# A change to a kernel

A Trainium2 kernel in raw Bass. Each change is traced through the code before it is run; then its result is given, and at the end why.

## The inputs

The reference program's inputs, by name, type and shape:

~~~text
x: float32 [8, 56, 256]
ctx_2048: float32 [8, 1500, 256]
mask_BxS2_bk0: bool [8, 1500]
L0_ffn_router_w: float32 [8, 256]
L0_ffn_down_w: float32 [8, 16, 256]
L0_ffn_up_w: float32 [8, 256, 16]
L1_ffn_router_w: float32 [16, 256]
L1_ffn_w_gate: float32 [16, 256, 176]
L1_ffn_w_up: float32 [16, 256, 176]
L1_ffn_w_down: float32 [16, 176, 256]
L1_ffn_sh_gate: float32 [256, 704]
L1_ffn_sh_up: float32 [256, 704]
L1_ffn_sh_down: float32 [704, 256]
L1_ffn_sh_gate_w: float32 [256, 1]
L2_xattn_Wq: float32 [256, 256]
L2_xattn_bq: float32 [256]
L2_xattn_Wkv: float32 [256, 512]
L2_xattn_bkv: float32 [512]
L2_xattn_Wp: float32 [256, 256]
L2_xattn_bp: float32 [256]
L2_ffn_router_w: float32 [8, 256]
L2_ffn_w1: float32 [8, 256, 64]
L2_ffn_w2: float32 [8, 64, 256]
L2_ffn_w3: float32 [8, 256, 64]
L3_xattn_wq: float32 [256, 2048]
L3_xattn_wk: float32 [256, 512]
L3_xattn_wv: float32 [256, 512]
L3_xattn_wo: float32 [2048, 256]
L3_xattn_wk_ctx: float32 [256, 512]
L3_xattn_wv_ctx: float32 [256, 512]
L3_xattn_q_norm_w: float32 [128]
L3_xattn_k_norm_w: float32 [128]
L3_ffn_gate_w: float32 [256, 16]
L3_ffn_w1: float32 [16, 256, 128]
L3_ffn_w2: float32 [16, 128, 256]
L3_ffn_w3: float32 [16, 256, 128]
L3_ffn_ws1: float32 [256, 256]
L3_ffn_ws2: float32 [256, 256]
L3_ffn_ws3: float32 [256, 256]
~~~

## The kernel

This version passes the check below. Parts that the changes do not touch are left out, as marked.

~~~python
from contextlib import ExitStack
import numpy as np
import concourse.bass as bass
from concourse import mybir
F32 = mybir.dt.float32
F32R = mybir.dt.float32r
BF16 = mybir.dt.bfloat16
FP16 = mybir.dt.float16
U8 = mybir.dt.uint8
U16 = mybir.dt.uint16
ALU = mybir.AluOpType
ACT = mybir.ActivationFunctionType
AX = mybir.AxisListType
B, S, D = 8, 56, 256
M = 1500
KC = D // 128
SLOT = 64
NT = B * SLOT // 128
TOK = NT * 128
CH = 125
NCH = M // CH
NB = 3
# ... lines 23 to 26 left out
class Signal:
    def __init__(self, sem):
        self.sem, self.base = sem, 0
    def at(self, n):
        return self.base + n
    def close(self, n):
        self.base += n
class Chain:
    def __init__(self, sem):
        self.sem, self.n = sem, 0
    def link(self, eng, ins):
        self.n = self.n + 1
        ins.then_inc(self.sem, 1)
        eng.wait_ge(self.sem, self.n)
class Core:
    pass
def signal(core, name):
    if name not in core.signals:
        core.signals[name] = Signal(core.ctx.enter_context(core.nc.semaphore(name)))
    return core.signals[name]
def open_core(nc, ctx, dram):
    core = Core()
    core.nc, core.ctx, core.dram, core.signals = nc, ctx, dram, {}
    def sb(name, shape, dt):
        return ctx.enter_context(nc.sbuf_tensor(name, shape, dt))
    core.x = sb("x_tok", [128, NT, D], F32)
    core.hn = sb("h_tok", [128, NT, D], F32)
    core.hT = sb("h_dim", [128, KC, TOK], F32)
    core.ident = sb("ident", [128, 128], F32)
    core.ident_b = sb("ident_b", [128, 128], BF16)
    core.halfneg = sb("halfneg", [128, 32], F32)
    core.pick = sb("pick", [128, 2], F32)
    core.dve = Chain(ctx.enter_context(nc.semaphore("dve_step")))
# ... lines 60 to 66 stand in the diff
            sp.dma_start(core.cT[:, k, b * M:(b + 1) * M],
                         core.dram["ctxT"][k * 128:(k + 1) * 128, b * M:(b + 1) * M]).then_inc(core.cT_loaded[t], 16)
def stage_start(core):
    nc, dram = core.nc, core.dram
    loaded = signal(core, "loaded")
    zeroed = signal(core, "zeroed")
    with nc.Block() as block:
        @block.sync
        def _(sp):
            sp.wait_ge(zeroed.sem, zeroed.at(1))
            for b in range(B):
                p = SLOT * (b % 2)
                sp.dma_start(core.x[p:p + S, b // 2, :], dram["x"][b]).then_inc(loaded.sem, 16)
            sp.dma_start(core.ident[:, :], dram["ident"]).then_inc(loaded.sem, 16)
            sp.dma_start(core.pick[:, :], dram["pick"]).then_inc(loaded.sem, 16)
            load_context(core, sp, 0)
            sp.wait_ge(loaded.sem, loaded.at(16 * (B + 2)))
        @block.vector
        def _(dve):
            dve.memset(core.x[:, :, :], 0.0).then_inc(zeroed.sem, 1)
            dve.memset(core.halfneg[:, :], -0.5).then_inc(zeroed.sem, 1)
            dve.wait_ge(loaded.sem, loaded.at(16 * (B + 2)))
# ... lines 89 to 95 stand in the diff
    with ExitStack() as st:
        stats = st.enter_context(nc.sbuf_tensor(f"ln_stats{normed.base}", [128, NT, 6], F32))
        mv = st.enter_context(nc.sbuf_tensor(f"ln_mv{normed.base}", [128, NT, 2], F32))
        ve = st.enter_context(nc.sbuf_tensor(f"ln_ve{normed.base}", [128, NT], F32))
# ... lines 100 to 109 stand in the diff
                last = dve.bn_stats(stats[:, t, :], core.x[:, t, :])
            core.dve.link(dve, last)
            for t in range(NT):
                last = dve.bn_aggr(mv[:, t, :], stats[:, t, :])
            core.dve.link(dve, last)
            dve.tensor_scalar(ve[:, :], mv[:, :, 1], EPS, None, ALU.add).then_inc(var_ready.sem, 1)
            dve.wait_ge(rstd_ready.sem, rstd_ready.at(1))
            for t in range(NT):
                dve.tensor_scalar(core.hn[:, t, :], core.x[:, t, :], mv[:, t, 0:1], rstd[:, t:t + 1],
                                  ALU.subtract, ALU.mult).then_inc(normed.sem, 1)
            dve.wait_ge(turned.sem, turned.at(1))
            dve.tensor_copy(core.hT[:, 0, :], ps[:, 0, :]).then_inc(hT_ready.sem, 1)
        @block.gpsimd
        def _(pool):
            pool.wait_ge(var_ready.sem, var_ready.at(1))
            pool.tensor_tensor(rstd[:, :], ve[:, :], core.halfneg[:, 0:NT], ALU.pow).then_inc(rstd_ready.sem, 1)
        @block.tensor
        def _(pe):
            for k in range(KC):
                for t in range(NT):
                    pe.wait_ge(normed.sem, normed.at(t + 1))
                    last = pe.transpose(ps[:, k, t * 128:(t + 1) * 128], core.hn[:, t, k * 128:(k + 1) * 128],
                                        core.ident[:, :])
                last.then_inc(turned.sem, 1)
        @block.scalar
        def _(act):
            act.wait_ge(turned.sem, turned.at(2))
            act.activation(core.hT[:, 1, :], ps[:, 1, :], ACT.Copy).then_inc(hT_ready.sem, 1)
    var_ready.close(1); rstd_ready.close(1); normed.close(NT); turned.close(KC); hT_ready.close(2)
def stage_memory_attention(core, first):
    nc, dram = core.nc, core.dram
    tag = "m0" if first else "m1"
    sig = {n: signal(core, n) for n in (
        "ctx_loaded", "ctxT_loaded", "mask_loaded", "mask_ready", "ma_scored", "ma_max", "ma_exp",
        "ma_turned", "ma_probs_dve", "ma_probs_act", "ma_read", "ma_added")}
    with ExitStack() as st:
# ... lines 146 to 160 left out
        block = st.enter_context(nc.Block())
        scale = float(D) ** -0.5
        W = M // NB
        @block.sync
# ... lines 165 to 170 stand in the diff
                src = dram["ctx"][b].rearrange("(n p c) d -> p n (c d)", n=NB, p=CH)
                dst = cN[:, b % 4, :, :].rearrange("p (n c) d -> p n (c d)", n=NB)
                for p in (slice(0, LONG), slice(LONG, CH)):
                    sp.dma_start(dst[p], src[p]).then_inc(core.cN_loaded[b % 4].sem, 16)
                if first and b in (1, 3):
                    load_context(core, sp, 2 + b // 2)
# ... lines 177 to 202 left out
        def _(act):
            for t in range(NT):
                act.wait_ge(sig["ma_max"].sem, sig["ma_max"].at(t + 1))
                if t >= 2:
                    act.wait_ge(sig["ma_turned"].sem, sig["ma_turned"].at(NB * (t - 1)))
                act.activation(probs[:, t % 2, :].rearrange("q (n c p) -> q n c p", n=NB, p=CH),
                               ps[:, t % 2, :, 0:W].rearrange("q n (p c) -> q n c p", p=CH),
                               ACT.Exp, bias=nmax[:, t:t + 1], scale=scale,
                               accum_out=zsum[:, t:t + 1]).then_inc(sig["ma_exp"].sem, 1)
                act.wait_ge(sig["ma_turned"].sem, sig["ma_turned"].at(NB * t + 2))
                if t >= 1:
                    act.wait_ge(sig["ma_read"].sem, sig["ma_read"].at(t))
                act.activation(probsT[:, 4:8, :], ps[0:CH, t % 2, 1, :].rearrange("p (c q) -> p c q", q=128),
                               ACT.Copy).then_inc(sig["ma_probs_act"].sem, 1)
# ... lines 217 to 283 left out
def stage_experts(core, tag, experts, top, chunks, gated, weighing, low=False, shared=None):
    nc, dram = core.nc, core.dram
    E = experts
    ER = E + (shared == "sigmoid")
    G = E + (shared is not None)
# ... lines 289 to 292 left out
    sig = {n: signal(core, n) for n in names}
    wsig = [signal(core, f"ex_weights_loaded{j}") for j in range(RING)]
    with ExitStack() as st:
        def sb(name, shape, dt):
            return st.enter_context(nc.sbuf_tensor(tag + name, shape, dt))
# ... lines 298 to 310 left out
        parts = sb("parts", [128, NT, 3, G], BF16)
# ... lines 312 to 318 left out
        if not low:
            hTp = sb("hTp", [128, 2, KC, TOK], F32R)
            wp = sb("wp", [128, 2, 2, HID], F32R)
        if low:
            hTb = sb("hTb", [128, KC, TOK], BF16)
            wb = sb("wb", [128, 2, 2 * KC * 128 + D], BF16)
# ... lines 325 to 332 stand in the diff
        @block.sync
        def _(sp):
            sp.dma_start(rw[:, :, :], dram[tag + "router"]).then_inc(sig["ex_router_loaded"].sem, 16)
            sp.dma_start(tri[:, :, :], dram[f"tri{E}"]).then_inc(sig["ex_router_loaded"].sem, 16)
            for c in range(chunks):
                if c >= RING:
                    sp.wait_ge(sig["ex_down"].sem, sig["ex_down"].at(c - RING + 1))
                load = wsig[c % RING]
                sp.dma_start(w[:, c % RING, :], dram[tag + "w"][c]).then_inc(load.sem, 16)
                sp.dma_start(rep[:, c % RING, :].bitcast(U16), dram[tag + "rep"][:, c * 128:(c + 1) * 128]).then_inc(load.sem, 16)
        def loaded(eng, c):
            eng.wait_ge(wsig[c % RING].sem, wsig[c % RING].at(32 * (c // RING + 1)))
        @block.vector
        def _(dve):
            link = lambda ins: core.dve.link(dve, ins)
            if low:
                dve.tensor_copy(hTb[:, :, :], core.hT[:, :, :]).then_inc(sig["ex_consts"].sem, 1)
# ... lines 350 to 355 left out
            dve.memset(a[:, :, :], 0.0).then_inc(sig["ex_consts"].sem, 1)
# ... lines 357 to 359 left out
                   .then_inc(sig["ex_consts"].sem, 1)
# ... lines 361 to 398 left out
            dve.tensor_copy(rest[:, :, :], gates[:, :, :]).then_inc(sig["ex_parts"].sem, 1)
            dve.wait_ge(sig["ex_gatesT"].sem, sig["ex_gatesT"].at(1))
            dve.tensor_copy(gT[:, :], gps).then_inc(sig["ex_gates"].sem, 1)
            for c in range(chunks):
# ... lines 403 to 413 left out
                src = hid if gated else sg
# ... lines 415 to 421 left out
        def _(act):
# ... lines 423 to 433 left out
            if shared == "sigmoid":
                act.activation(es1[:, :, :], sh[:, :, E:ER], ACT.Exp).then_inc(sig["ex_exp"].sem, 1)
            for c in range(chunks):
# ... lines 437 to 439 left out
                act.activation(sg[:, c % 2, :], psw[:, c % 2, 0, 0:B * S], ACT.Silu).then_inc(sig["ex_silu"].sem, 1)
                w_hi(c + 2)
        @block.tensor
        def _(pe):
            pe.wait_ge(sig["ex_router_loaded"].sem, sig["ex_router_loaded"].at(32))
            for t in range(NT):
                for k in range(KC):
# ... lines 447 to 462 stand in the diff
                    pe.wait_ge(sig["ex_cast"].sem, sig["ex_cast"].at(c + 1))
                else:
                    pe.wait_ge(sig["ex_lo"].sem, sig["ex_lo"].at(c + 1))
                for n in range(2 if gated else 1):
                    passes = [(k, x, y) for k in range(KC) for x, y in (PASSES[:1] if low else PASSES)]
                    for k, x, y in passes:
                        at = (n * KC + k) * 128
# ... lines 470 to 477 stand in the diff
                for t in range(NT):
# ... lines 479 to 488 stand in the diff
                 ("ex_gates", 1), ("ex_consts", 2), ("ex_hi", chunks * (not low)), ("ex_lo", chunks * (not low)),
                 ("ex_h_hi", 1 - low), ("ex_cast", chunks * low), ("ex_hidden", chunks),
                 ("ex_silu", chunks), ("ex_used", 1), ("ex_act", chunks), ("ex_down", chunks),
                 ("ex_router_loaded", 32)):
        sig[n].close(k)
# ... lines 494 to 498 left out
    e, _, i, s = EXPERTS[tag]
# ... lines 500 to 504 left out
TQ = B * S
# ... lines 506 to 517 left out
SLOTS = (0, 1, 2)
# ... lines 519 to 523 left out
def stage_keys(core):
    nc, dram = core.nc, core.dram
# ... lines 526 to 528 left out
    sig = {n: signal(core, n) for n in names}
# ... lines 530 to 532 left out
    with ExitStack() as st:
        sb = lambda n, s, d: st.enter_context(nc.sbuf_tensor("kv_" + n, s, d))
# ... lines 535 to 551 left out
        pt = st.enter_context(nc.psum_tensor("kv_pt", [128, 2, KC, 512], F32))
        queries = Queries(core, st)
        block = st.enter_context(nc.Block())
# ... lines 555 to 608 left out
            dve.wait_ge(sig["lin_w"].sem, sig["lin_w"].at(32))
# ... lines 610 to 644 left out
        def _(pool):
            def context_lo(q):
                if q < NG:
                    pool.wait_ge(sig["kv_c_hi"].sem, sig["kv_c_hi"].at(q + 1))
                    pool.tensor_tensor(cp[:, q % 2, 1, :, :], core.cT[:, :, q * QC * CH:(q + 1) * QC * CH],
                                       cp[:, q % 2, 0, :, :].bitcast(F32), ALU.subtract).then_inc(sig["kv_c_lo"].sem, 1)
            context_lo(0)
            context_lo(1)
            for q in range(NG):
                context_lo(q + 2)
                pool.wait_ge(sig["kv_scaled"].sem, sig["kv_scaled"].at(q + 1))
                if q >= 2:
                    pool.wait_ge(sig["kv_quantised"].sem, sig["kv_quantised"].at(q - 1))
                scale = spread(rs[:, q % 2, :].rearrange("p (c n) -> p c n", c=QC), 3, HD2)
                pool.tensor_tensor(k16[:, q % 2, :].rearrange("p (c n d) -> p c n d", c=QC, d=HD2),
                                   kv[:, q % 2, :, 0:D].rearrange("p c (n d) -> p c n d", d=HD2), scale, ALU.mult)\
                    .then_inc(sig["kv_rounded"].sem, 1)
# ... lines 662 to 666 left out
                        act.wait_ge(sig["made"].sem, sig["made"].at(QC * (q - 1)))
# ... lines 668 to 673 left out
                act.wait_ge(sig["made"].sem, sig["made"].at(n + 1))
# ... lines 675 to 694 left out
            pe.wait_ge(sig["lin_w"].sem, sig["lin_w"].at(32))
# ... lines 696 to 707 left out
                      .then_inc(sig["made"].sem, 1)
# ... lines 709 to 738 left out
    link = lambda ins: core.dve.link(eng, ins)
# ... lines 740 to 752 left out
    at = SLOT * (h % 2)
# ... lines 754 to 758 left out
class Queries:
    def __init__(self, core, st):
        self.core = core
        nc = core.nc
        names = ("q_w", "q_bias", "q_made", "q_ready", "q_turned", "q_copied", "q_stored")
        self.sig = {n: signal(core, n) for n in names}
        sb = lambda n, s, d: st.enter_context(nc.sbuf_tensor("q_" + n, s, d))
# ... lines 766 to 777 left out
        core, sig = self.core, self.sig
# ... lines 779 to 781 left out
        core, sig = self.core, self.sig
# ... lines 783 to 789 left out
        core, sig = self.core, self.sig
# ... lines 791 to 793 left out
    def made(self, pe):
        core, sig = self.core, self.sig
# ... lines 796 to 803 left out
        core, sig, q = self.core, self.sig, self.q
        link = lambda ins: core.dve.link(dve, ins)
# ... lines 806 to 816 left out
        core, sig = self.core, self.sig
# ... lines 818 to 824 left out
        sig = self.sig
# ... lines 826 to 830 left out
    def close(self):
        for n, k in (("q_w", 32), ("q_bias", 1), ("q_made", 1), ("q_ready", 1), ("q_turned", 1),
                     ("q_copied", 1), ("q_stored", 32)):
            self.sig[n].close(k)
# ... lines 835 to 845 left out
def stage_quantised_attention(core):
    nc, dram = core.nc, core.dram
    names = ("qa_scored", "qa_maxed", "qa_final", "qa_scored2", "qa_exped", "qa_rounded", "qa_pv", "qa_evac",
             "qa_const", "qa_minus", "qa_vmax", "qa_vscale", "qa_vready", "qa_svrow", "qa_wp")
    sem = {n: core.ctx.enter_context(nc.semaphore(n)) for n in names}
    aux, vload, stored, gathered = ([core.ctx.enter_context(nc.semaphore(f"qa_{n}{j}")) for j in range(2)]
                                    for n in ("aux", "vload", "stored", "gathered"))
    VC = NC2 // VPART
# ... lines 854 to 859 left out
    with ExitStack() as st:
        sb = lambda n, s, d: st.enter_context(nc.sbuf_tensor("qa_" + n, s, d))
# ... lines 862 to 875 left out
        pa = st.enter_context(nc.psum_tensor("qa_pa", [128, 3, 512], F32))
        pb = st.enter_context(nc.psum_tensor("qa_pb", [128, 4, 512], F32))
        pv = st.enter_context(nc.psum_tensor("qa_pv", [128, 512], F32))
        block = st.enter_context(nc.Block())
        def wait(eng, name, value):
            if value > 0:
                eng.wait_ge(sem[name], value)
# ... lines 883 to 968 left out
        def _(pool):
# ... lines 970 to 972 left out
            def values(pair, part):
# ... lines 974 to 978 left out
                src = vst[0:CH, j, at:at + VC, :].rearrange("p c (e d) -> p c e d", d=HD2)
# ... lines 980 to 1081 left out
        def _(dve):
# ... lines 1083 to 1100 left out
            for n, (kind, h, t, col) in enumerate(units):
# ... lines 1102 to 1109 left out
                else:
                    src = pa[0:1, SLOTS[n % 3], 0:TQ]
# ... lines 1112 to 1149 left out
def stage_project(core):
    nc = core.nc
    made, added = signal(core, "made"), signal(core, "pj_added")
    with ExitStack() as st:
        ps = st.enter_context(nc.psum_tensor("pj_ps", [128, NT, 512], F32))
        block = st.enter_context(nc.Block())
        @block.tensor
        def _(pe):
            for t in range(NT):
                for k in range(KC):
                    pe.matmul(ps[:, t, 0:D], core.oT[:, k, t * 128:(t + 1) * 128], core.wp[:, k, :], start=(k == 0),
                              stop=False)
                pe.matmul(ps[:, t, 0:D], core.ones_p[:, :], core.bp_3[:, :], start=False, stop=True).then_inc(made.sem, 1)
        @block.vector
        def _(dve):
            for t in range(NT):
                dve.wait_ge(made.sem, made.at(t + 1))
                dve.tensor_tensor(core.x[:, t, :], ps[:, t, 0:D], core.x[:, t, :], ALU.add).then_inc(added.sem, 1)
    made.close(NT); added.close(NT)
HG, KG, HDG = 16, 4, 128
HALF = HDG // 2
QW, KW = HG * HDG, KG * HDG
PAIR = 2 * S
CB = NCH // 4
NB = 3
BANK = NCH * CH // NB
UNITS = HG // 2
RMS_EPS = 1e-6
def stage_grouped_inputs(core):
    nc, dram = core.nc, core.dram
    names = ("lin_w", "ahead", "gi_tables", "made", "copied", "gi_v_made", "squared", "var_ready", "rstd_ready", "normed",
             "gi_rotated", "turned", "gi_out", "gi_v_out", "stored_once")
    sig = {n: signal(core, n) for n in names}
    HA = HG + KG
    with ExitStack() as st:
        sb = lambda n, s, d: st.enter_context(nc.sbuf_tensor("gi_" + n, s, d))
# ... lines 1186 to 1190 left out
        raw = sb("raw", [128, 2, HA, HDG], F32)
        var = sb("var", [128, HA], F32)
        rstd = sb("rstd", [128, HA], F32)
        n_ = sb("n", [128, HA, 2, HALF], F32)
# ... lines 1195 to 1200 stand in the diff
        block = st.enter_context(nc.Block())
        kinds = ((0, 0, HG), (1, HG, HA))
        @block.sync
# ... lines 1204 to 1209 stand in the diff
                    sp.dma_start(dram["v_self"][2 * t + j], v[SLOT * j:SLOT * j + S, t, :])\
                      .then_inc(sig["stored_once"].sem, 16)
            sp.wait_ge(sig["stored_once"].sem, sig["stored_once"].at(16 * 2 * NT))
# ... lines 1213 to 1226 left out
                last.then_inc(sig["made"].sem, 1)
# ... lines 1228 to 1236 left out
                pe.wait_ge(sig["gi_rotated"].sem, sig["gi_rotated"].at(t + 1))
# ... lines 1238 to 1240 left out
                        pe.wait_ge(sig["gi_out"].sem, sig["gi_out"].at(n - 1))
# ... lines 1242 to 1247 left out
        def _(act):
            def square(t):
                act.wait_ge(sig["made"].sem, sig["made"].at(t + 1))
                if t >= 2:
                    act.wait_ge(sig["normed"].sem, sig["normed"].at(t - 1))
                act.activation(raw[:, t % 2, :, :], ps[:, :, :], ACT.Copy).then_inc(sig["copied"].sem, 1)
                if t >= 1:
                    act.wait_ge(sig["var_ready"].sem, sig["var_ready"].at(t))
                act.wait_ge(sig["copied"].sem, sig["copied"].at(t + 1))
# ... lines 1257 to 1262 stand in the diff
                    square(t + 1)
                for c in range(HA // 4):
                    n = t * (HA // 4) + c
                    act.wait_ge(sig["turned"].sem, sig["turned"].at(n + 1))
                    for j in range(2):
                        src = pt[:, n % 2, :].rearrange("p (h b s) -> p b h s", h=4, b=2)[:, j, :, 0:S]
                        dst = core.qT[:, 2 * t + j, 4 * c:4 * c + 4, :] if c < HG // 4 else core.kT[:, 2 * t + j, :, :]
                        ins = act.activation(dst, src, ACT.Copy)
                    ins.then_inc(sig["gi_out"].sem, 1)
        @block.gpsimd
        def _(pool):
            for t in range(NT):
                pool.wait_ge(sig["var_ready"].sem, sig["var_ready"].at(t + 1))
                pool.tensor_tensor(rstd[:, :], var[:, :], core.halfneg[:, 0:HA], ALU.pow)\
                    .then_inc(sig["rstd_ready"].sem, 1)
        @block.vector
        def _(dve):
            link = lambda ins: core.dve.link(dve, ins)
            dve.wait_ge(sig["lin_w"].sem, sig["lin_w"].at(32))
            for i in range(2):
                for f in range(2):
                    for a in range(2):
                        ins = dve.tensor_tensor(by[:, i, f, a, :], norm_w[:, i, a * HALF:(a + 1) * HALF],
# ... lines 1286 to 1299 stand in the diff
                    for a in range(2):
                        ins = dve.tensor_tensor(r[:, lo:hi, a, :], n_[:, lo:hi, a, :],
                                                spread(by[:, i, 0, a, :], 1, hi - lo), ALU.mult)
# ... lines 1303 to 1311 stand in the diff
                 ("gi_out", steps), ("gi_v_out", NT), ("stored_once", 16 * 2 * NT)):
# ... lines 1313 to 1331 stand in the diff
        V = sb("V", [CH, NCH + 1, KW], F32)
        ss = sb("ss", [CH, 2, KG], F32)
        rstd = sb("rstd", [CH, 2, KG], F32)
        kn = sb("kn", [CH, 3, KG, HDG + 1], F32)
# ... lines 1336 to 1352 left out
        block = st.enter_context(nc.Block())
# ... lines 1354 to 1356 left out
        def wait(eng, name, value):
            if not (isinstance(value, int) and value <= 0):
                eng.wait_ge(sem[name], value)
# ... lines 1360 to 1371 left out
            return core.qT[:, bass.ds(b, 1), :, :].rearrange("p o h s -> p (o h) s")
        def own_in(b):
# ... lines 1374 to 1385 stand in the diff
                                 src[bass.ds(b, 1), :, :, n * CB * CH:(n + 1) * CB * CH].rearrange("o p k m -> (o p) k m"))\
                      .then_inc(sem[f"ga_ct{n % 2}"], 16)
                wait(sp, "ga_pv", KG * b)
                sp.dma_start(V[0:S, NCH, :], dram["v_self"][bass.ds(b, 1)].rearrange("o s n -> (o s) n"))\
                  .then_inc(sem["ga_vself"], 16)
            run(sp, body)
        @block.gpsimd
        def _(pool):
            def k_lo(b, c):
                wait(pool, "ga_k_hi", NCH * b + c + 1)
                pool.tensor_tensor(keys_at(1, c), kf[:, c % 2, :, :], keys_at(0, c), ALU.subtract)\
                    .then_inc(sem["ga_k_lo"], 1)
            def body(b, last_batch):
                for c in range(NCH):
                    wait(pool, "ga_summed", NCH * b + c + 1)
                    pool.tensor_tensor(rstd[:, c % 2, :], ss[:, c % 2, :], core.halfneg[0:CH, 0:KG], ALU.pow)\
                        .then_inc(sem["ga_rstd"], 1)
                    if c >= 2:
                        k_lo(b, c - 2)
                k_lo(b, NCH - 2)
                k_lo(b, NCH - 1)
# ... lines 1407 to 1414 stand in the diff
                if i == 1:
                    if c < 2:
                        wait(pe, "ga_probs_dve", 2 * (UNITS * b - 2 + c) + 2)
                    wait(pe, "ga_v_out", n - 1)
                else:
# ... lines 1420 to 1423 left out
                    wait(pe, "ga_normed", n - 2)
# ... lines 1425 to 1430 left out
                last.then_inc(sem[("ga_made", "ga_v_made")[i]], 1)
            def turn_keys(b, c):
                wait(pe, "ga_normed", NCH * b + c + 1)
                wait(pe, "ga_k_out", NCH * b + c - 1)
                if c < 2:
                    wait(pe, "ga_probs_act", UNITS * b - 1 + c)
                for h in range(KG):
                    last = pe.transpose(ps[:, c % 2, 2, h * 128:h * 128 + CH], kn[:, c % 3, h, 0:HDG],
                                        core.ident[0:CH, 0:CH])
                last.then_inc(sem["ga_turned_k"], 1)
            def pair_of_heads(x, u):
# ... lines 1442 to 1447 stand in the diff
                    wait(pe, "ga_exped", 2 * UNITS * b)
                for u in range(first, first + count, 4):
                    n = min(4, first + count - u)
# ... lines 1451 to 1501 left out
            def body(b, last_batch):
                first, second = range(6), range(6, NCH + 1)
# ... lines 1504 to 1537 left out
                products(b, KG - 1, first)
                products(b, KG - 1, second)
# ... lines 1540 to 1555 stand in the diff
                   .then_inc(sem["ga_ct_lo"], 1)
            def k_out(b, c):
                wait(dve, "ga_turned_k", NCH * b + c + 1)
                wait(dve, "ga_k_lo", NCH * b + c - 1)
                dve.tensor_scalar(kf[:, c % 2, :, :],
                                  ps[:, c % 2, 2, :].rearrange("p (h n) -> p h n", h=KG)[:, :, 0:CH],
                                  kw[:, :], None, ALU.mult).then_inc(sem["ga_k_out"], 1)
            def own_top(b, first, count):
                wait(dve, "ga_own_scored", 2 * b + 1 + int(first > 0))
# ... lines 1565 to 1578 left out
            def scaled(b, u):
                m = UNITS * b + u
                wait(dve, "ga_exped", 2 * m + 2)
                dve.tensor_reduce(zs[:, u % 2:u % 2 + 1], z[:, u % 2, :], AX.X, ALU.add).then_inc(sem["ga_rz"], 1)
# ... lines 1583 to 1585 left out
                wait(dve, "ga_own_turned", KG * b + u // 2 - 1)
                dve.tensor_scalar(own_probs[:, u % 4, :], own_e[:, u % 2, :], rz[:, u % 2:u % 2 + 1], None, ALU.mult)
# ... lines 1588 to 1595 stand in the diff
                        wait(dve, "ga_own_hi", 2 * (b + 1))
                        dve.tensor_tensor(qb[:, 1, :, :], queries(b), qb[:, 0, :, :], ALU.subtract)\
                           .then_inc(sem["ga_own"], 1)
                        dve.tensor_tensor(Ko[:, 1, :, :], own_in(b), Ko[:, 0, :, :], ALU.subtract).then_inc(sem["ga_own"], 1)
                    if c % CB == 1 and c // CB < 3:
                        ct_lo(b, c // CB + 1)
                    wait(dve, "ga_squared", n + 1)
                    dve.tensor_reduce(ss[:, c % 2, :], sq[:, c % 3, :, :], AX.X, ALU.add).then_inc(sem["ga_summed"], 1)
                    if c >= 2:
                        k_out(b, c - 2)
                    wait(dve, "ga_rstd", n + 1)
                    dve.tensor_tensor(kn[:, c % 3, :, 0:HDG], k_bank(c).rearrange("p (h d) -> p h d", h=KG),
                                      spread(rstd[:, c % 2, :], 2, HDG), ALU.mult).then_inc(sem["ga_normed"], 1)
# ... lines 1609 to 1631 left out
        def _(act):
# ... lines 1633 to 1641 left out
            def ct_hi(b, n):
                wait(act, f"ga_ct{n % 2}", 16 * (2 * b + n // 2 + 1))
                wait(act, "ga_v_made", NCH * b + CB * (n - 1))
                act.activation(ctp[:, n % 2, 0, :, :], ct[:, n % 2, :, :], ACT.Copy).then_inc(sem["ga_ct_hi"], 1)
            def k_hi(b, c):
                wait(act, "ga_k_out", NCH * b + c + 1)
                act.activation(keys_at(0, c), kf[:, c % 2, :, :], ACT.Copy).then_inc(sem["ga_k_hi"], 1)
            def square(b, c):
                n = NCH * b + c
                wait(act, "ga_made", n + 1)
                wait(act, "ga_turned_k", n - 2)
                act.activation(sq[:, c % 3, :, 0:HDG], k_bank(c).rearrange("p (h d) -> p h d", h=KG),
                               ACT.Square).then_inc(sem["ga_squared"], 1)
            def v_out(b, c):
                wait(act, "ga_v_made", NCH * b + c + 1)
                if c == 0:
# ... lines 1658 to 1665 stand in the diff
                        act.activation(qb[:, 0, :, :], queries(b), ACT.Copy).then_inc(sem["ga_own_hi"], 1)
                        act.activation(Ko[:, 0, :, :], own_in(b), ACT.Copy).then_inc(sem["ga_own_hi"], 1)
                    if c % CB == 1 and c // CB < 3:
                        ct_hi(b, c // CB + 1)
# ... lines 1670 to 1680 left out
                for u in range(UNITS):
# ... lines 1682 to 1697 left out
                    def out_of(k):
# ... lines 1699 to 1701 left out
                        act.activation(core.qT[:, bass.ds(b, 1), 4 * k:4 * k + 4, :].rearrange("p o h s -> p (o h) s"),
                                       out.rearrange("p (h s) -> p h s", h=4), ACT.Copy).then_inc(sem["ga_o_out"], 1)
# ... lines 1704 to 1707 left out
                    if u == UNITS - 1:
                        out_of(k)
# ... lines 1710 to 1728 stand in the diff
                last.then_inc(sig["made"].sem, 1)
        @block.vector
        def _(dve):
            for t in range(NT):
                dve.wait_ge(sig["made"].sem, sig["made"].at(t + 1))
                for j in range(2):
# ... lines 1735 to 1741 stand in the diff
    with nc.Block() as block:
        @block.sync
        def _(sp):
            for b in range(B):
                p = SLOT * (b % 2)
                sp.dma_start(core.dram["out"][b], core.x[p:p + S, b // 2, :]).then_inc(stored.sem, 16)
            sp.wait_ge(stored.sem, stored.at(16 * B))
    stored.close(16 * B)
def build(nc, dram):
    with ExitStack() as ctx:
        core = open_core(nc, ctx, dram)
        core.cT_loaded = [ctx.enter_context(nc.semaphore(f"ctxT_loaded{j}")) for j in range(NT)]
        core.cN_loaded = [Signal(ctx.enter_context(nc.semaphore(f"ctx_loaded{j}"))) for j in range(4)]
# ... lines 1755 to 1757 left out
        dram["att"] = nc.dram_tensor("att_dram", (H2, 128, TQ), F32, kind="Internal").ap()
        dram["v_rows"] = nc.dram_tensor("v_dram", (CH, KEYS // CH, D), F32, kind="Internal").ap()
# ... lines 1760 to 1766 stand in the diff
            stage_experts(core, "L0", 8, 2, chunks_of("L0"), False, "softmax")
        def layer2(core):
            stage_norm(core)
# ... lines 1770 to 1779 left out
        with ExitStack() as low:
            core.vmax = low.enter_context(nc.sbuf_tensor("vmax", [128, D], F32))
            with ExitStack() as early:
                core.cT = early.enter_context(nc.sbuf_tensor("ctxT", [128, KC, B * M], F32))
# ... lines 1784 to 1790 left out
            core.kload = [ctx.enter_context(nc.semaphore(f"keys_loaded{j}")) for j in range(2 * KBUF)]
            core.qload = [ctx.enter_context(nc.semaphore(f"queries_loaded{j}")) for j in range(QBUF)]
# ... lines 1793 to 1795 left out
            core.bp_3 = low.enter_context(nc.sbuf_tensor("p_b_3", [3, D], BF16))
            core.ones_p = low.enter_context(nc.sbuf_tensor("p_ones", [3, 128], BF16))
            core.oT = low.enter_context(nc.sbuf_tensor("p_oT", [128, KC, TOK], F32))
            layer4(core)
# ... lines 1800 to 1805 stand in the diff
            @block.sync
            def _(sp):
                for dst, name in ((core.wq, "L3_wq"), (core.wk, "L3_wk"), (core.wv, "L3_wv")):
                    sp.dma_start(dst[:, :, :], dram[name]).then_inc(signal(core, "ahead").sem, 16)
# ... lines 1810 to 1834 left out
        e, _, per, sh = EXPERTS[tag]
# ... lines 1836 to 1891 left out
    dram = {k[3:]: nc.dram_tensor(k, v.shape, mybir.dt.from_np(v.dtype), kind="ExternalInput").ap()
            for k, v in arrays.items()}
# ... lines 1894 to 1896 left out
~~~

## The check

Each version is built for the chip and then run in the instruction-level simulator with its race detector on. The run must end, and the outputs must be finite and agree with the reference within bounds. A version can fail by a data race, a semaphore race, a deadlock, NaN or inf, wrong values, a read of memory that it has not written, or a refusal by the build. The simulator fills memory that was never written with NaN and refuses most reads of bytes that still belong to an earlier tile.

## Change 1, to the kernel above

~~~diff
--- before.py
+++ after.py
@@ -60,7 +60,7 @@
     core.act = Chain(ctx.enter_context(nc.semaphore("act_step")))
     core.pool = Chain(ctx.enter_context(nc.semaphore("pool_step")))
     return core
-LONG = 112
+LONG = 120
 def load_context(core, sp, t):
     for b in range(2 * t, 2 * t + 2):
         for k in range(KC):
@@ -89,7 +89,7 @@
             dve.tensor_copy(core.ident_b[:, :], core.ident[:, :]).then_inc(zeroed.sem, 1)
     loaded.close(16 * (B + 2))
     zeroed.close(3)
-def stage_norm(core, first=False):
+def stage_norm(core):
     nc = core.nc
     var_ready, rstd_ready = signal(core, "var_ready"), signal(core, "rstd_ready")
     normed, turned, hT_ready = signal(core, "normed"), signal(core, "turned"), signal(core, "hT_ready")
@@ -100,10 +100,6 @@
         rstd = st.enter_context(nc.sbuf_tensor(f"ln_rstd{normed.base}", [128, NT], F32))
         ps = st.enter_context(nc.psum_tensor(f"ln_ps{normed.base}", [128, KC, TOK], F32))
         block = st.enter_context(nc.Block())
-        @block.sync
-        def _(sp):
-            if first:
-                load_context(core, sp, 1)
         @block.vector
         def _(dve):
             for t in range(NT):
@@ -165,6 +161,8 @@
         def _(sp):
             sp.dma_start(mask_u8[:, :], dram["mask"]).then_inc(sig["mask_loaded"].sem, 16)
             sp.dma_start(selF[:, :, :], dram["batch_sel"]).then_inc(sig["mask_loaded"].sem, 16)
+            if first:
+                load_context(core, sp, 1)
             for b in range(B):
                 if b >= 4:
                     sp.wait_ge(sig["ma_read"].sem, sig["ma_read"].at((b - 4) // 2 + 1))
@@ -325,8 +323,8 @@
             wd = sb("wd", [128, 2, D], F32)
         psw = st.enter_context(nc.psum_tensor(tag + "psw", [128, 2, 3, 512], F32))
         psy = st.enter_context(nc.psum_tensor(tag + "psy", [128, NT, D], F32))
-        logits = psw[:, 0, 0, 0:NT * ER].rearrange("p (t e) -> p t e", t=NT)
-        gps = psw[0:3 * G, 1, 0, 0:TOK // 2].bitcast(BF16)
+        logits = psw[:, 0, 2, 0:NT * ER].rearrange("p (t e) -> p t e", t=NT)
+        gps = psw[0:3 * G, 1, 2, 0:TOK // 2].bitcast(BF16)
         block = st.enter_context(nc.Block())
         def tok(ap):
             return ap.rearrange("p (b s) -> p b s", s=SLOT)[:, :, 0:S]
@@ -447,16 +445,8 @@
                     last = pe.matmul(logits[:, t, :], core.hT[:, k, t * 128:(t + 1) * 128], rw[:, k, :],
                                      start=(k == 0), stop=(k == KC - 1))
             last.then_inc(sig["ex_logits"].sem, 1)
-            pe.wait_ge(sig["ex_parts"].sem, sig["ex_parts"].at(1))
-            for t in range(NT):
-                last = pe.transpose(gps[:, t * 128:(t + 1) * 128],
-                                    parts[:, t, :, :].rearrange("p n g -> p (n g)"), core.ident_b[:, :])
-            last.then_inc(sig["ex_gatesT"].sem, 1)
-            pe.wait_ge(sig["ex_consts"].sem, sig["ex_consts"].at(2))
-            def hidden(c):
+            def hidden_of(c):
                 loaded(pe, c)
-                if c == 0:
-                    pe.wait_ge(sig["ex_gates"].sem, sig["ex_gates"].at(1))
                 if c >= 2:
                     pe.wait_ge(sig["ex_act"].sem, sig["ex_act"].at(c - 1))
                 if low:
@@ -470,8 +460,24 @@
                         wt, hT = (wb[:, c % 2, :], hTb) if low else (wp[:, c % 2, x, :], hTp[:, y, :, :])
                         pe.matmul(psw[:, c % 2, n, 0:B * S], wt[:, at:at + 128], tok(hT[:, k, :]),
                                   start=((k, x, y) == passes[0]), stop=((k, x, y) == passes[-1]))
+            def gates_of(c):
+                if c == 0:
+                    pe.wait_ge(sig["ex_gates"].sem, sig["ex_gates"].at(1))
                 pe.matmul(psw[:, c % 2, 2, 0:B * S], rep[:, c % RING, :], tok(gT[:, :]),
                           start=True, stop=True).then_inc(sig["ex_hidden"].sem, 1)
+            if not low:
+                for c in range(min(2, chunks)):
+                    hidden_of(c)
+            pe.wait_ge(sig["ex_parts"].sem, sig["ex_parts"].at(1))
+            for t in range(NT):
+                last = pe.transpose(gps[:, t * 128:(t + 1) * 128],
+                                    parts[:, t, :, :].rearrange("p n g -> p (n g)"), core.ident_b[:, :])
+            last.then_inc(sig["ex_gatesT"].sem, 1)
+            pe.wait_ge(sig["ex_consts"].sem, sig["ex_consts"].at(2))
+            for c in range(min(2, chunks)):
+                if low:
+                    hidden_of(c)
+                gates_of(c)
             def down(c):
                 pe.wait_ge(sig["ex_act"].sem, sig["ex_act"].at(c + 1))
                 wt = wd[:, c % 2, :] if low else w[:, c % RING, WID - D:WID]
@@ -479,10 +485,10 @@
                     last = pe.matmul(psy[:, t, :], a[:, c % 2, t * 128:(t + 1) * 128], wt,
                                      start=(c == 0 and t % 2 == 0), stop=(c == chunks - 1), skip_group_check=True)
                 last.then_inc(sig["ex_down"].sem, 1)
-            hidden(0)
             for c in range(chunks):
-                if c + 1 < chunks:
-                    hidden(c + 1)
+                if 2 <= c + 1 < chunks:
+                    hidden_of(c + 1)
+                    gates_of(c + 1)
                 down(c)
     two = 1 + (shared == "sigmoid")
     for n, k in (("ex_logits", 1), ("ex_shift", two), ("ex_exp", two), ("ex_parts", 1), ("ex_gatesT", 1),
@@ -1195,6 +1201,8 @@
         rot = sb("rot", [128, 2, HA, 2, HALF], F32)
         tmp = sb("tmp", [128, HA, 2, HALF], F32)
         v = sb("v", [128, NT, KW], F32)
+        w_raw = sb("w_raw", [128, 2, KC, KW], F32)
+        raw_loaded = signal(core, "ex_weights_loaded0")
         ps = st.enter_context(nc.psum_tensor("gi_ps", [128, HA, HDG], F32))
         pv = st.enter_context(nc.psum_tensor("gi_pv", [128, 512], F32))
         pt = st.enter_context(nc.psum_tensor("gi_pt", [128, 2, 512], F32))
@@ -1204,6 +1212,10 @@
         def _(sp):
             for dst, name in ((norm_w, "L3_norm"), (turn, "L3_turn")):
                 sp.dma_start(dst[:, :, :], dram[name]).then_inc(sig["lin_w"].sem, 16)
+            for n, name in enumerate(("L3_wk_ctx", "L3_wv_ctx")):
+                sp.dma_start(w_raw[:, n, :, :], dram[name]).then_inc(raw_loaded.sem, 16)
+            src = dram["ctxT"].rearrange("(k p) (b m) -> b p k m", p=128, b=B)
+            sp.dma_start(core.ga_ct[:, 0, :, :], src[0, :, :, 0:CB * CH]).then_inc(core.ga_ahead["ga_ct0"], 16)
             for t in range(NT):
                 sp.wait_ge(sig["gi_v_out"].sem, sig["gi_v_out"].at(t + 1))
                 for j in range(2):
@@ -1257,6 +1269,8 @@
                 act.activation(sq[:, :, :], raw[:, t % 2, :, :], ACT.Square).then_inc(sig["squared"].sem, 1)
                 act.wait_ge(sig["gi_v_made"].sem, sig["gi_v_made"].at(t + 1))
                 act.activation(v[:, t, :], pv[:, :], ACT.Copy).then_inc(sig["gi_v_out"].sem, 1)
+            act.wait_ge(core.ga_ahead["ga_ct0"], 16)
+            act.activation(core.ga_ctp[:, 0, 0, :, :], core.ga_ct[:, 0, :, :], ACT.Copy).then_inc(core.ga_ahead["ga_ct_hi"], 1)
             square(0)
             for t in range(NT):
                 if t + 1 < NT:
@@ -1286,14 +1300,24 @@
                                                 turn[:, f, :], ALU.mult)
             ins.then_inc(sig["gi_tables"].sem, 1)
             dve.wait_ge(sig["gi_tables"].sem, sig["gi_tables"].at(1))
-            for t in range(NT):
+            dve.wait_ge(raw_loaded.sem, raw_loaded.at(32))
+            for n in range(2):
+                link(dve.tensor_copy(core.ga_w[:, 0, n, :, :], w_raw[:, n, :, :]))
+                link(dve.tensor_tensor(core.ga_w[:, 1, n, :, :], w_raw[:, n, :, :], core.ga_w[:, 0, n, :, :], ALU.subtract))
+            dve.wait_ge(core.ga_ahead["ga_ct_hi"], 1)
+            dve.tensor_tensor(core.ga_ctp[:, 0, 1, :, :], core.ga_ct[:, 0, :, :], core.ga_ctp[:, 0, 0, :, :], ALU.subtract)\
+               .then_inc(core.ga_ahead["ga_ct_lo"], 1)
+            def variance(t):
                 dve.wait_ge(sig["squared"].sem, sig["squared"].at(t + 1))
                 link(dve.tensor_reduce(var[:, :], sq[:, :, :], AX.X, ALU.add))
-                link(dve.tensor_scalar(var[:, :], var[:, :], 1.0 / HDG, RMS_EPS, ALU.mult, ALU.add))
-                dve.tensor_copy(tmp[:, 0, 0, 0:1], var[:, 0:1]).then_inc(sig["var_ready"].sem, 1)
+                dve.tensor_scalar(var[:, :], var[:, :], 1.0 / HDG, RMS_EPS, ALU.mult, ALU.add)                   .then_inc(sig["var_ready"].sem, 1)
+            variance(0)
+            for t in range(NT):
                 dve.wait_ge(sig["rstd_ready"].sem, sig["rstd_ready"].at(t + 1))
                 dve.tensor_tensor(n_[:, :, :, :].rearrange("p h a d -> p h (a d)"), raw[:, t % 2, :, :],
                                   spread(rstd[:, :], 2, HDG), ALU.mult).then_inc(sig["normed"].sem, 1)
+                if t + 1 < NT:
+                    variance(t + 1)
                 dve.wait_ge(sig["normed"].sem, sig["normed"].at(t + 1))
                 r = rot[:, t % 2, :, :, :]
                 for i, lo, hi in kinds:
@@ -1303,9 +1327,9 @@
                         ins = dve.tensor_tensor(tmp[:, lo:hi, a, :], n_[:, lo:hi, 1 - a, :],
                                                 spread(by[:, i, 1, 1 - a, :], 1, hi - lo), ALU.mult)
                 link(ins)
-                dve.tensor_tensor(r[:, :, 0, :], r[:, :, 0, :], tmp[:, :, 0, :], ALU.subtract)
-                link(dve.tensor_tensor(r[:, :, 1, :], r[:, :, 1, :], tmp[:, :, 1, :], ALU.add))
-                dve.tensor_copy(n_[:, 0, 0, 0:1], r[:, 0, 0, 0:1]).then_inc(sig["gi_rotated"].sem, 1)
+                link(dve.tensor_tensor(r[:, :, 0, :], r[:, :, 0, :], tmp[:, :, 0, :], ALU.subtract))
+                dve.tensor_tensor(r[:, :, 1, :], r[:, :, 1, :], tmp[:, :, 1, :], ALU.add).then_inc(sig["gi_rotated"].sem, 1)
+    raw_loaded.close(32)
     steps = NT * (HA // 4)
     for n, k in (("lin_w", 32), ("ahead", 48), ("gi_tables", 1), ("made", NT), ("copied", NT), ("gi_v_made", NT), ("squared", NT),
                  ("var_ready", NT), ("rstd_ready", NT), ("normed", NT), ("gi_rotated", NT), ("turned", steps),
@@ -1313,19 +1337,17 @@
         sig[n].close(k)
 def stage_grouped_attention(core):
     nc, dram = core.nc, core.dram
-    names = ("ga_const", "ga_loaded", "ga_ct0", "ga_ct1", "ga_vself", "ga_made", "ga_v_made", "ga_squared", "ga_summed",
-             "ga_rstd", "ga_normed", "ga_turned_k", "ga_k_out", "ga_k_hi", "ga_k_lo", "ga_ct_hi", "ga_ct_lo", "ga_own_hi", "ga_v_out",
+    names = ("ga_const", "ga_loaded", "ga_vself", "ga_made", "ga_v_made", "ga_squared", "ga_summed",
+             "ga_rstd", "ga_normed", "ga_turned_k", "ga_k_out", "ga_k_hi", "ga_k_lo", "ga_own_hi", "ga_v_out",
              "ga_own", "ga_own_scored", "ga_scored", "ga_bmax", "ga_rmax", "ga_max", "ga_exped", "ga_rz", "ga_scaled", "ga_turned",
              "ga_probs_dve", "ga_probs_act", "ga_own_turned", "ga_own_out", "ga_pv", "ga_o_out")
     sem = {n: core.ctx.enter_context(nc.semaphore(n)) for n in names}
+    sem.update(core.ga_ahead)
     scale = HDG ** -0.5
     with ExitStack() as st:
         sb = lambda n, s, d: st.enter_context(nc.sbuf_tensor("ga_" + n, s, d))
-        w = sb("w", [128, 2, 2, KC, KW], F32R)
+        w, ct, ctp = core.ga_w, core.ga_ct, core.ga_ctp
         kw = sb("kw", [128, 1], F32)
-        ct = sb("ct", [128, 2, KC, CB * CH], F32)
-        w_raw = (core.hn[:, :, :].rearrange("p (k a) d -> p k (a d)", k=KC), core.hT[:, :, :])
-        ctp = sb("ctp", [128, 2, 2, KC, CB * CH], F32R)
         K = sb("K", [128, 2, KG, NCH * CH], F32R)
         Ko = sb("Ko", [128, 2, KG, S], F32R)
         kf = core.hT[:, :, 0:KG * CH].rearrange("p c (h n) -> p c h n", n=CH)
@@ -1374,12 +1396,10 @@
             return core.kT[:, bass.ds(b, 1), :, :].rearrange("p o h n -> p (o h) n")
         @block.sync
         def _(sp):
-            sp.dma_start(w_raw[0], dram["L3_wk_ctx"]).then_inc(sem["ga_loaded"], 16)
-            sp.dma_start(w_raw[1], dram["L3_wv_ctx"]).then_inc(sem["ga_loaded"], 16)
             sp.dma_start(kw[:, :], dram["L3_k_norm"]).then_inc(sem["ga_loaded"], 16)
             sp.dma_start(later_f, dram["causal"]).then_inc(sem["ga_loaded"], 16)
             def body(b, last_batch):
-                for n in range(4):
+                for n in range(int(isinstance(b, int) and b == 0), 4):
                     wait(sp, "ga_ct_lo", 4 * b + n - 1)
                     src = dram["ctxT"].rearrange("(k p) (b m) -> b p k m", p=128, b=B)
                     sp.dma_start(ct[:, n % 2, :, :],
@@ -1407,8 +1427,6 @@
             run(pool, body)
         @block.tensor
         def _(pe):
-            pe.wait_ge(sem["ga_loaded"], 64)
-            pe.wait_ge(sem["ga_const"], 8)
             def make(b, c, i):
                 n = NCH * b + c
                 wait(pe, "ga_ct_lo", 4 * b + c // CB + 1)
@@ -1442,6 +1460,8 @@
                 return qb[:, x, 2 * u:2 * u + 2, :].rearrange("p h s -> p (h s)")
             def own_scores(b, first, count):
                 if first == 0:
+                    if isinstance(b, int) and b == 0:
+                        wait(pe, "ga_const", 4)
                     wait(pe, "ga_own", 2 * (b + 1))
                     wait(pe, "ga_o_out", KG * b)
                 else:
@@ -1540,16 +1560,12 @@
             run(pe, body)
         @block.vector
         def _(dve):
-            dve.wait_ge(sem["ga_loaded"], 64)
+            dve.wait_ge(sem["ga_loaded"], 32)
             dve.tensor_copy(later[:, :, :], spread(later_f[:, 0:S], 1, UNITS // 2)).then_inc(sem["ga_const"], 1)
             dve.tensor_copy(same[:, :], later_f[:, S:S + PAIR]).then_inc(sem["ga_const"], 1)
-            for n in range(2):
-                dve.tensor_copy(w[:, 0, n, :, :], w_raw[n]).then_inc(sem["ga_const"], 1)
             dve.tensor_scalar(kw[:, :], kw[:, :], HDG ** 0.5, None, ALU.mult).then_inc(sem["ga_const"], 1)
             dve.memset(sq[:, :, :, HDG:HDG + 1], RMS_EPS * HDG).then_inc(sem["ga_const"], 1)
-            dve.wait_ge(sem["ga_const"], 6)
-            for n in range(2):
-                dve.tensor_tensor(w[:, 1, n, :, :], w_raw[n], w[:, 0, n, :, :], ALU.subtract).then_inc(sem["ga_const"], 1)
+            dve.wait_ge(sem["ga_const"], 4)
             def ct_lo(b, n):
                 wait(dve, "ga_ct_hi", 4 * b + n + 1)
                 dve.tensor_tensor(ctp[:, n % 2, 1, :, :], ct[:, n % 2, :, :], ctp[:, n % 2, 0, :, :], ALU.subtract)\
@@ -1588,8 +1604,6 @@
                 dve.tensor_scalar(probs[:, u % 2, :, :], probs[:, u % 2, :, :],
                                   rz[:, u % 2:u % 2 + 1], None, ALU.mult).then_inc(sem["ga_scaled"], 1)
             def body(b, last_batch):
-                if isinstance(b, int) and b == 0:
-                    ct_lo(b, 0)
                 for c in range(NCH):
                     n = NCH * b + c
                     if c == 3:
@@ -1658,8 +1672,6 @@
                     wait(act, "ga_pv", KG * b)
                 act.activation(V[:, c, :], v_bank(c), ACT.Copy).then_inc(sem["ga_v_out"], 1)
             def body(b, last_batch):
-                if isinstance(b, int) and b == 0:
-                    ct_hi(b, 0)
                 for c in range(NCH):
                     if c == 2:
                         wait(act, "ga_scored", NB * UNITS * b)
@@ -1710,19 +1722,24 @@
             run(act, body)
 def stage_grouped_project(core):
     nc, dram = core.nc, core.dram
-    sig = {n: signal(core, n) for n in ("lin_w", "made", "gi_out")}
+    sig = {n: signal(core, n) for n in ("made", "gi_out")}
+    loaded = [signal(core, f"ex_weights_loaded{j}") for j in range(4)]
+    part = HG // 4
     with ExitStack() as st:
         wo = st.enter_context(nc.sbuf_tensor("gp_wo", [128, HG, D], F32))
         ps = st.enter_context(nc.psum_tensor("gp_ps", [128, NT, 512], F32))
         block = st.enter_context(nc.Block())
         @block.sync
         def _(sp):
-            sp.dma_start(wo[:, :, :], dram["L3_wo"]).then_inc(sig["lin_w"].sem, 16)
+            for j in range(4):
+                sp.dma_start(wo[:, j * part:(j + 1) * part, :], dram["L3_wo"][:, j * part:(j + 1) * part, :])\
+                  .then_inc(loaded[j].sem, 16)
         @block.tensor
         def _(pe):
-            pe.wait_ge(sig["lin_w"].sem, sig["lin_w"].at(16))
             for t in range(NT):
                 for h in range(HG):
+                    if t == 0 and h % part == 0:
+                        pe.wait_ge(loaded[h // part].sem, loaded[h // part].at(16))
                     for j in range(2):
                         last = pe.matmul(ps[SLOT * j:SLOT * j + S, t, 0:D], core.qT[:, 2 * t + j, h, :], wo[:, h, :],
                                          start=(h == 0), stop=(h == HG - 1))
@@ -1735,7 +1752,9 @@
                     rows = slice(SLOT * j, SLOT * j + S)
                     ins = dve.tensor_tensor(core.x[rows, t, :], ps[rows, t, 0:D], core.x[rows, t, :], ALU.add)
                 ins.then_inc(sig["gi_out"].sem, 1)
-    sig["lin_w"].close(16); sig["made"].close(NT); sig["gi_out"].close(NT)
+    for j in range(4):
+        loaded[j].close(16)
+    sig["made"].close(NT); sig["gi_out"].close(NT)
 def stage_end(core):
     nc = core.nc
     stored = signal(core, "stored")
@@ -1760,7 +1779,7 @@
         dram["v_self"] = nc.dram_tensor("v_self", (B, S, KW), F32, kind="Internal").ap()
         dram["q_parts"] = nc.dram_tensor("q_dram", (2, D, TQ), F32, kind="Internal").ap()
         def layer0(core):
-            stage_norm(core, True)
+            stage_norm(core)
             stage_memory_attention(core, True)
         def layer1(core):
             stage_norm(core)
@@ -1800,6 +1819,10 @@
         late, late_w = ExitStack(), ExitStack()
         core.qT = late.enter_context(nc.sbuf_tensor("q_heads", [128, B, HG, S], F32))
         core.kT = late.enter_context(nc.sbuf_tensor("own_keys", [128, B, KG, S], F32))
+        core.ga_w = late.enter_context(nc.sbuf_tensor("ga_w", [128, 2, 2, KC, KW], F32R))
+        core.ga_ct = late.enter_context(nc.sbuf_tensor("ga_ct", [128, 2, KC, CB * CH], F32))
+        core.ga_ctp = late.enter_context(nc.sbuf_tensor("ga_ctp", [128, 2, 2, KC, CB * CH], F32R))
+        core.ga_ahead = {n: ctx.enter_context(nc.semaphore(n)) for n in ("ga_ct0", "ga_ct1", "ga_ct_hi", "ga_ct_lo")}
         core.wq, core.wk, core.wv = (late_w.enter_context(nc.sbuf_tensor("L3_" + n, [128, KC, m], F32))
                                      for n, m in (("wq", QW), ("wk", KW), ("wv", KW)))
         with nc.Block() as block:
~~~

### Trace

1. Hunks in order.
 - `LONG` 112→120: partition split of the `cN` loads.
 - `stage_norm` loses its sync block; `load_context(core, sp, 1)` moves to the memory attention's SP queue.
 - Experts: `logits` moves to bank (0,2) of `psw` and `gps` to (1,2). `hidden` splits into `hidden_of` and `gates_of`, and without `low` the first two `hidden_of` go ahead of the gate transposes.
 - Grouped inputs: new `w_raw`, `raw_loaded`, early `ct`/`ctp`/`w` work, reordered variance, two dummy copies removed.
 - Grouped attention: `w`, `ct`, `ctp` and four semaphores come from `core`; waits on `ga_loaded` and `ga_const` shrink.
 - Project: `wo` in four loads on four semaphores.
 - Build: new tensors in `late`.

2. `LONG`. The slices are 0:120 and 120:125, so all 125 partitions are covered, and still two DMAs of 16 each go to `cN_loaded[b % 4]`. The total per batch is unchanged.

3. `load_context(1)`. It issues 2 batches × KC = 4 DMAs to `cT_loaded[1]`. Does any removed block strand a wait? The norm prints no wait on it. SP reaches the load before its first `ma_read` wait (b = 4), so no cycle forms. The region of `cT` belongs to batches 2 and 3 only.

4. Experts, PSUM. `psw` is 2×3 banks of 2 KiB and `psy` takes 2, eight in all. `hidden_of(0)` writes (0,0) and, if gated, (0,1); `hidden_of(1)` writes (1,0),(1,1). DVE may be reading `logits` in (0,2) meanwhile. The Trainium skill's PSUM page makes a collision a matter of bank and quadrant, and these banks are disjoint. `start` clears only its own bank. `gates_of(0)` overwrites (0,2) after `ex_gates` reaches 1, which DVE posts after the softmax chain; `gates_of(1)` overwrites (1,2) after the same wait, and the `gT` copy was the last reader of `gps`.

5. Experts, order. Without `low`, PE now waits `ex_lo` at 1, and at 2 where there is a second chunk, before `ex_parts`. Can DVE be behind `ex_gatesT` when it owes `ex_lo`? The producer of `ex_lo` is left out. ACT shows `w_hi(c + 2)` at the end of its chunk loop, so chunks 0 and 1 are prepared before that loop. If the lo halves are made alike, ahead of the gates, no cycle exists; the printed lines show none.

6. A second question there: `hidden_of` reads `hTp[:, y]` with y = 1 for the lo part, and `pe.wait_ge(sig["ex_consts"].sem, ...at(2))` now follows it. The line ending `.then_inc(sig["ex_consts"].sem, 1)` after the `a` memset is probably the writer of that lo half, on DVE. If `ex_lo` is posted by a later DVE instruction, that engine's strict FIFO covers the read; if another engine posts it, nothing printed does. The producer is unseen, so this stays a risk and is not a finding.

7. Chunks ≥ 2. The loop runs `2 <= c + 1 < chunks`: at c = 0 only `down(0)`, at c = 1 `hidden_of(2)`, `gates_of(2)`, `down(1)`. `hidden_of(2)` waits `ex_act` at 1, freeing slot 0. Before, `hidden(1)` also preceded `down(0)`. With `low`, each chunk's hidden still precedes its gates. `ex_hidden` increments remain one per chunk, in order.

8. Grouped inputs, the early loads. `raw_loaded` gets 2×16 and DVE waits `at(32)`, the full count. `src[0, :, :, 0:CB * CH]` is [128, 2, 375], matching `ga_ct[:, 0]`. ACT waits `ga_ct0` ≥ 16, writes the hi half, `ga_ct_hi` = 1; DVE waits 1, subtracts, `ga_ct_lo` = 1. The two DVE steps per weight are separated by `link`. ACT waits for nothing of DVE's before that, so no cycle. All operands are SBUF.

9. Variance order. DVE: variance(0); at t = 0 normed, variance(1), rotate 0. variance(1) needs `squared` 2, from ACT's `square(1)`, which precedes ACT's outputs of t = 0 and needs `made` 2. Could PE make tile 1 only after turning tile 0, which needs `gi_rotated` 1? With the old ACT order that would already stick: five turns per tile, the third awaiting `gi_out` 1 while ACT sits in `square(1)`. So PE makes tile 1 first. Middle trip t = 1: variance(2) needs `square(2)`, which comes after ACT's outputs of tile 0, needing rotate 0, already issued. Last trip t = 3: no variance.

10. Reuse there. `var` is rewritten after `rstd_ready` t+1, so Pool has read it. Pool rewrites `rstd` after `var_ready` t+2, and the `n_` instruction reading the old `rstd` stands earlier in DVE's FIFO, with a completed `link` between. `raw` is kept by `normed`. `rot[:, t % 2]` is rewritten at t after variance(t), whose `squared` t+1 follows ACT's outputs of tile t−2, hence PE's reads. The first half of `r` is linked before the second posts `gi_rotated`, so dropping the dummy copies loses nothing. `var` is updated in place after a `link`.

11. Space in grouped inputs, per partition: `qT`+`kT` 35840, `ga_w` 16384, `ct` 6000, `ctp` 12000, `wq/wk/wv` 24576, `raw` 20480, `n_` 10240, `sq` 10240 by its use, `rot` 20480, `tmp` 10240, `v` 8192, `w_raw` 8192, x/hn/hT 12288, small ones about 5000: near 200,000 of about 212,800. Some declarations are unseen, but the margin is over 12 KiB.

12. Grouped attention. For b = 0 SP starts at n = 1: n = 2 waits `ga_ct_lo` 1, already met, and raises `ga_ct0` to 32; `ct_hi(0, 2)` waits 16·(0+1+1) = 32. For b = 1, n = 0: `ct_lo` 3, count 48, wait 16·3. `ct_hi` and `ct_lo` for (0,0) are dropped and their increments come from the inputs stage, so the sums agree. PE's first make waits `ga_ct_lo` 1, and `w` was finished in an earlier Block. `ga_loaded` now has two DMAs, 32; `ga_const` has four increments, wait 4. PE's `own_scores(0, first=0)` waits 4 and `ga_own`, itself posted by DVE after its constants. `ident` predates the stage. Any wait on the old 8 in an unprinted line cannot be judged.

13. Project. Each quarter of `wo` (four heads) has its own semaphore, and PE waits at h = 0, 4, 8, 12 of t = 0; later t reuse. Closes are 16 each; `ex_weights_loaded0` was closed by 32 before. `lin_w` is no longer incremented or closed there.

14. Weighing. Every printed count, bank and reuse agrees. The riskiest access is `hidden_of` reading `hTp` before the `ex_consts` wait, held only by `pe.wait_ge(sig["ex_lo"].sem, sig["ex_lo"].at(c + 1))`; a race there or a deadlock on `ex_lo` is the likeliest failure. The forecast is a pass, with that reservation.

Verdict before the run: it passes the check (chance of passing: 69 in 100).

### Result

The version passed the check. It also gave the right result on a Trainium2 chip.

## Why change 1 passed

A near version failed with a data race:

~~~text
RaceCondition: Single-core race (core 0)
WRITE(gi_n) without proper synchronization with prior op WRITE(gi_n) which is DVE instruction #1993, but this WRITE is only synchronized with DVE instructions through #1992.
Prior Instruction I-21170 : DVE TensorCopy wait:S[dve_step]>=270 out=[dt.float32@gi_n_set:[[2560, 128], [1, 1]]] in=[dt.float32@gi_rot_set:[[5120, 128], [1, 1]]]  update:S[gi_rotated]++1
Current Instruction I-21172 : DVE TensorTensor wait:S[rstd_ready]>=9 out=[dt.float32@gi_n_set:[[2560, 128], [1, 2560]]] in=[dt.float32@gi_raw_set+2560:[[5120, 128], [1, 2560]], dt.float32@gi_rstd_set:[[20, 128], [1, 20], [0, 128]]] op=AluOpType.mult  update:S[normed]++1
~~~

From that version to this one:

~~~diff
--- before.py
+++ after.py
@@ -1328,7 +1328,6 @@
                                                 spread(by[:, i, 1, 1 - a, :], 1, hi - lo), ALU.mult)
                 link(ins)
-                dve.tensor_tensor(r[:, :, 0, :], r[:, :, 0, :], tmp[:, :, 0, :], ALU.subtract)
-                link(dve.tensor_tensor(r[:, :, 1, :], r[:, :, 1, :], tmp[:, :, 1, :], ALU.add))
-                dve.tensor_copy(n_[:, 0, 0, 0:1], r[:, 0, 0, 0:1]).then_inc(sig["gi_rotated"].sem, 1)
+                link(dve.tensor_tensor(r[:, :, 0, :], r[:, :, 0, :], tmp[:, :, 0, :], ALU.subtract))
+                dve.tensor_tensor(r[:, :, 1, :], r[:, :, 1, :], tmp[:, :, 1, :], ALU.add).then_inc(sig["gi_rotated"].sem, 1)
     raw_loaded.close(32)
     steps = NT * (HA // 4)
~~~

The place most easily broken is DVE's rewrite of `n_`. `variance(t + 1)` now runs before tile t's rotation, so between that rotation's last instruction and the next multiply into `n_` DVE waits only on `rstd_ready`. Pool posts that signal after a `var_ready` increment issued before the rotation, so it says nothing of the rotation's end.

The near version still ended the rotation with `dve.tensor_copy(n_[:, 0, 0, 0:1], r[:, 0, 0, 0:1])`. The message names that copy (I-21170, #1993) and the next multiply (I-21172, waiting `rstd_ready` >= 9), synchronized only through #1992. Before change 1, the `link` calls of the next tile's variance stood between copy and multiply and protected the pair.

This version drops the copy. The add into `r[:, :, 1, :]` posts `gi_rotated` itself, and the subtract is linked. The last write of `n_` is then the multiply, waited through `normed.at(t + 1)`, and its readers end with `link(ins)`. The add's target in `rot` returns two tiles later, after further links.

The rule, from the message: two DVE writes of the same bytes need a wait or an explicit drain, not program order alone. The Trainium skill's VectorE page shows the like for a same-engine read after write, on the chip; no chip run of the near version is shown.

The trace in hindsight. The forecast was right. Step 10 decided it: the linked subtract and the add posting `gi_rotated` make the dummy copy into `n_` unnecessary. It checked `var`, `rstd`, `raw`, `rot` and `r`, but never followed the rewrite of `n_`, the buffer the near version raced on, nor saw that moving the variance took away its protecting links.



Steps 5 and 6 rested on left-out producers of `ex_lo` and `ex_consts`, and guessed them; step 11 on unseen declarations; step 12 on unseen waits on the old 8. The result settles these for this version: no deadlock on `ex_lo`, no race on `hTp` that the checker sees, the tensors fit, and no wait is stranded. The chip gave the right result as well.

To carry over. When work carrying same-engine waits is moved earlier in a DVE loop, list the buffers rewritten in the next trip and check that a wait that covers each last access, or an explicit drain, still stands between it and the rewrite, dummy signalling copies included.
